# A change to a kernel

A Trainium2 kernel in Tile for eight cores. Each change is traced through the code before it is run; then its result is given, and at the end why.

## The inputs

From the reference program:

~~~python
kernel_name = 'mk_vit_tower_d1_tok_img1024_r4_cdf952'
~~~

The reference program's inputs, by name, type and shape, before any split over the cores:

~~~text
x: bfloat16 [16, 3, 256, 256]
L0_tok_scharr: bfloat16 [2, 1, 3, 3]
L0_attn_W_dq: bfloat16 [256, 64]
L0_attn_W_uq: bfloat16 [64, 256]
L0_attn_W_dkv: bfloat16 [256, 64]
L0_attn_W_uk: bfloat16 [64, 256]
L0_attn_W_uv: bfloat16 [64, 256]
L0_attn_W_o: bfloat16 [256, 256]
L0_ffn_weight: bfloat16 [256, 256]
~~~

## The kernel

This version passes the check below.

~~~python
import concourse.bass as bass
import concourse.tile as tile
from concourse import mybir
from concourse.libnrt import PhysicalAddress
from concourse.replica_groups import get_dma_mask_from_physical, logical_to_physical_core_id
F32 = mybir.dt.float32
F16 = mybir.dt.float16
BF16 = mybir.dt.bfloat16
ALU = mybir.AluOpType
ACT = mybir.ActivationFunctionType
AX = mybir.AxisListType.X
GRAY = (0.2989, 0.587, 0.114)
EPS = 1e-5
def input_shard_spec():
    return {"x": (("core_a", "core_b", "hbm"), None, None, None)}
def kernel(tc, ins, outs):
    nc = tc.nc
    x = ins["x"]
    out = outs[0]
    scharr = ins["L0_tok_scharr"]
    with (
        tc.sbuf_pool(name="const", bufs=1) as cp,
        tc.sbuf_pool(name="work", bufs=2) as wp,
        tc.sbuf_pool(name="pt", bufs=3) as ptp,
        tc.psum_pool(name="ps1", bufs=2) as ps1,
        tc.psum_pool(name="ps2", bufs=3) as ps2,
        tc.psum_pool(name="psm", bufs=1) as psm,
    ):
        with tc.manual_schedule():
            kb = cp.tile([128, 18], BF16, name="kb")
            nc.sync.dma_start(
                out=kb[:],
                in_=scharr[:, :, :, :].rearrange("e o y x -> (o e y x)").unsqueeze(0).broadcast_to([128, 18]),
            )
            X = cp.tile([128, 2, 2, 3, 256], BF16, name="X")
            Wd = cp.tile([128, 2, 2, 64], BF16, name="Wd")
            WU = cp.tile([128, 512], BF16, name="WU")
            Wo = cp.tile([128, 2, 256], BF16, name="Wo")
            Wf = cp.tile([128, 2, 256], BF16, name="Wf")
            def load_x(b):
                for r in range(2):
                    nc.sync.dma_start(
                        out=X[:, b, r],
                        in_=x[b, :, r * 128 : (r + 1) * 128, :].rearrange("c p w -> p c w"),
                    )
            load_x(0)
            nc.sync.dma_start(out=Wd[:, :, 0], in_=ins["L0_attn_W_dq"][:, :].rearrange("(t p) d -> p t d", p=128))
            nc.sync.dma_start(out=Wd[:, :, 1], in_=ins["L0_attn_W_dkv"][:, :].rearrange("(t p) d -> p t d", p=128))
            nc.sync.dma_start(out=WU[0:64, 0:256], in_=ins["L0_attn_W_uq"][:, :])
            nc.sync.dma_start(out=WU[64:128, 0:256], in_=ins["L0_attn_W_uk"][:, :])
            nc.sync.dma_start(out=WU[64:128, 256:512], in_=ins["L0_attn_W_uv"][:, :])
            load_x(1)
            nc.sync.dma_start(out=Wf[:], in_=ins["L0_ffn_weight"][:, :].rearrange("(t p) d -> p t d", p=128))
            nc.sync.dma_start(out=Wo[:], in_=ins["L0_attn_W_o"][:, :].rearrange("(t p) d -> p t d", p=128))
            warm = cp.tile([128, 1], F32, name="warm")
            nc.vector.memset(warm[:], 1.0)
            nc.scalar.activation(out=warm[:], in_=warm[:], func=ACT.Exp)
            zt = cp.tile([128, 512], BF16, name="zt")
            nc.gpsimd.memset(zt[:].bitcast(F32), 0.0)
            idf = cp.tile([128, 128], F32, name="idf")
            nc.gpsimd.memset(idf[:], 1.0)
            nc.gpsimd.affine_select(
                out=idf[:], in_=idf[:], pattern=[[1, 128]], compare_op=ALU.is_equal, fill=0.0,
                base=0, channel_multiplier=-1,
            )
            band = cp.tile([128, 3, 132], F16, name="band")
            nc.gpsimd.memset(band[:], 1.0)
            for dy in range(3):
                nc.gpsimd.affine_select(
                    out=band[:, dy], in_=band[:, dy], pattern=[[1, 132]], compare_op=ALU.is_equal,
                    fill=0.0, base=-3 + dy, channel_multiplier=-1,
                )
            G = cp.tile([128, 2, 2, 258], F16, name="G")
            nc.gpsimd.memset(G[:, :, :, 0:1], 0.0)
            nc.gpsimd.memset(G[:, :, :, 257:258], 0.0)
            T = cp.tile([128, 6, 386], F16, name="T")
            nc.vector.memset(T[:], 0.0)
            idb = cp.tile([128, 128], BF16, name="idb")
            idh = cp.tile([128, 128], F16, name="idh")
            nc.vector.tensor_copy(out=idb[:], in_=idf[:])
            nc.vector.tensor_copy(out=idh[:], in_=idf[:])
            pm = cp.tile([128, 2], F32, name="pm")
            cst = cp.tile([128, 2], F32, name="cst")
            for par in range(2):
                nc.vector.reduce_sum(
                    out=pm[:, par : par + 1], in_=idf[:].rearrange("p (j a c) -> p j a c", a=2, c=16)[:, :, par, :],
                    axis=mybir.AxisListType.XY,
                )
                nc.vector.reduce_sum(
                    out=cst[:, par : par + 1], in_=idf[:].rearrange("p (j c) -> p j c", c=32)[:, :, 16 - 16 * par], axis=AX
                )
            sel = cp.tile([128, 2, 128], F16, name="sel")
            ones = cp.tile([128, 256], F16, name="ones")
            crow = cp.tile([128, 2, 128], F16, name="crow")
            kbf = cp.tile([128, 2, 3, 3], F32, name="kbf")
            nc.vector.tensor_scalar(
                out=kbf[:].rearrange("p e y x -> p (e y x)"), in0=kb[:], scalar1=0.5, scalar2=None, op0=ALU.mult
            )
            P0 = cp.tile([128, 6, 132], F16, name="P0")
            P1 = cp.tile([128, 6, 132], F16, name="P1")
            P2 = cp.tile([128, 6, 132], F16, name="P2")
            def tap(dy, i, P, eng):
                k = kbf[:, i // 3, dy, i % 3 : i % 3 + 1]
                if eng is nc.scalar:
                    eng.activation(out=P[:, i], in_=band[:, dy], func=ACT.Copy, scale=k)
                else:
                    eng.tensor_scalar(out=P[:, i], in0=band[:, dy], scalar1=k, scalar2=None, op0=ALU.mult)
            def join_taps(e, last):
                i = slice(3 * e, 3 * e + 3)
                if last:
                    nc.vector.tensor_tensor(out=T[:, i, 128:260], in0=P0[:, i], in1=P1[:, i], op=ALU.add)
                else:
                    nc.vector.tensor_tensor(out=P1[:, i], in0=P1[:, i], in1=P2[:, i], op=ALU.add)
            t0 = [wp.tile([128, 2, 256], F32, name="t0") for b in range(2)]
            t1 = [wp.tile([128, 2, 256], F32, name="t1") for b in range(2)]
            def gray0(b, r):
                nc.scalar.mul(out=t0[b][:, r], in_=X[:, b, r, 0], mul=GRAY[0])
            def gray1(b, r):
                nc.vector.scalar_tensor_tensor(
                    out=t1[b][:, r], in0=X[:, b, r, 1], scalar=GRAY[1], in1=t0[b][:, r], op0=ALU.mult, op1=ALU.add
                )
            def gray2(b, r):
                nc.vector.scalar_tensor_tensor(
                    out=G[:, b, r, 1:257], in0=X[:, b, r, 2], scalar=GRAY[2], in1=t1[b][:, r], op0=ALU.mult,
                    op1=ALU.add,
                )
            def conv(b, gap=None):
                E = ps1.tile([128, 2, 512], F32, name="E", tag="s1")
                for e in range(2):
                    for r in range(2):
                        for dx in range(3):
                            nc.tensor.matmul(
                                E[:, r, e * 256 : e * 256 + 256], lhsT=T[:, e * 3 + dx, 130:258],
                                rhs=G[:, b, r, dx : dx + 256], start=(e == 0 and dx == 0), stop=False,
                                skip_group_check=True,
                            )
                if gap is not None:
                    gap()
                for e in range(2):
                    for dx in range(3):
                        last = e == 1 and dx == 2
                        nc.tensor.matmul(
                            E[:, 0, e * 256 : e * 256 + 256], lhsT=T[0:32, e * 3 + dx, 2:130],
                            rhs=G[0:32, b, 1, dx : dx + 256], start=False, stop=last, skip_group_check=True,
                        )
                        nc.tensor.matmul(
                            E[:, 1, e * 256 : e * 256 + 256], lhsT=T[96:128, e * 3 + dx, 258:386],
                            rhs=G[96:128, b, 0, dx : dx + 256], start=False, stop=last, skip_group_check=True,
                            tile_position=(96, 0),
                        )
                return E
            h = [cp.tile([128, 2, 256], F16, name=f"h{b}") for b in range(2)]
            hT = [None, None]
            QT, KT = [None] * 2, [None] * 2
            nhalf = cp.tile([128, 2], F32, name="nhalf")
            nc.vector.memset(nhalf[:], -0.5)
            def rstd(mv, tag):
                ve = wp.tile([128, 2], F32, name=f"ve{tag}")
                rs = wp.tile([128, 2], F32, name=f"rs{tag}")
                nc.vector.tensor_scalar(out=ve[:], in0=mv[:, :, 1], scalar1=EPS, scalar2=None, op0=ALU.add)
                nc.gpsimd.tensor_tensor(out=rs[:], in0=ve[:], in1=nhalf[:], op=ALU.pow)
                return rs
            def absolute(b, E, am, r):
                nc.scalar.activation(out=am[0][:, r], in_=E[:, r], func=ACT.Abs)
            def edge_tiles():
                return (
                    wp.tile([128, 2, 512], F16, name="a"), wp.tile([128, 2, 6], F32, name="st"),
                    wp.tile([128, 2, 2], F32, name="mv"),
                )
            def edge(b, am, r):
                nc.vector.tensor_tensor(out=h[b][:, r], in0=am[0][:, r, 0:256], in1=am[0][:, r, 256:512], op=ALU.add)
            def stat(src, am, r):
                nc.vector.bn_stats(out=am[1][:, r], in_=src[:, r])
            def aggr(am):
                for r in range(2):
                    nc.vector.bn_aggr(out=am[2][:, r], in_=am[1][:, r])
            def norm(b, am, rs):
                mv = am[2]
                hn = wp.tile([128, 2, 256], F16, name="hn")
                for r in range(2):
                    nc.vector.tensor_scalar(
                        out=hn[:, r], in0=h[b][:, r], scalar1=mv[:, r, 0:1], scalar2=rs[:, r : r + 1],
                        op0=ALU.subtract, op1=ALU.mult,
                    )
                return hn
            def transpose_h(b, hn):
                QT[b] = wp.tile([128, 2, 256], F16, name="QT")
                KT[b] = wp.tile([128, 2, 2, 256], F16, name="KT")
                hT[b] = wp.tile([128, 2, 2, 128], F16, name="hT")
                if b == 0:
                    tpt = []
                    for r in range(2):
                        tps = ps2.tile([128, 2, 128], F16, name="tps", tag="s2")
                        for t in range(2):
                            nc.tensor.transpose(tps[:, t], hn[:, r, t * 128 : (t + 1) * 128], idh[:])
                        tpt.append(tps)
                    nc.scalar.copy(out=hT[b][:, :, 0], in_=tpt[0][:])
                    nc.vector.tensor_copy(out=hT[b][:, :, 1], in_=tpt[1][:])
                else:
                    tps = ps2.tile([128, 2, 2, 128], F16, name="tps", tag="s2")
                    for r in range(2):
                        for t in range(2):
                            nc.tensor.transpose(tps[:, t, r], hn[:, r, t * 128 : (t + 1) * 128], idh[:])
                    nc.scalar.copy(out=hT[b][:], in_=tps[:])
            qkt = {}
            def project_q(b, gs, pool, tag):
                bank = pool.tile([128, 2, 256], F32, name=f"q{tag}", tag=tag)
                for g in gs:
                    qkt[b, g, 0] = bank
                    for t in range(2):
                        nc.tensor.matmul(
                            bank[:, g], lhsT=WQ[:, t, g * 128 : g * 128 + 128],
                            rhs=hT[b][:, t].rearrange("p r c -> p (r c)"), start=(t == 0), stop=(t == 1),
                        )
            def project_k(b, g, pool, tag, pars=(0, 1)):
                bank = pool.tile([128, 2, 256], F32, name=f"k{tag}", tag=tag)
                for i, par in enumerate(pars):
                    qkt[b, g, 1, par] = bank
                    o = bank[:, par]
                    nc.tensor.matmul(
                        o, lhsT=crow[:, par], rhs=ones[:], start=(i == 0), stop=False, skip_group_check=True
                    )
                    for t in range(2):
                        nc.tensor.matmul(
                            o, lhsT=WK[:, t, par, g * 128 : g * 128 + 128],
                            rhs=hT[b][:, t].rearrange("p r c -> p (r c)"), start=False, stop=(t == 1),
                            skip_group_check=True,
                        )
            def take_q(b, gs, eng=None):
                i = slice(gs[0], gs[-1] + 1)
                if eng is nc.vector:
                    eng.tensor_copy(out=QT[b][:, i], in_=qkt[b, gs[0], 0][:, i])
                else:
                    nc.scalar.copy(out=QT[b][:, i], in_=qkt[b, gs[0], 0][:, i])
            def take_k(b, g, pars=(0, 1), eng=None):
                i = slice(pars[0], pars[-1] + 1)
                if eng is nc.vector:
                    eng.tensor_copy(out=KT[b][:, g, i], in_=qkt[b, g, 1, pars[0]][:, i])
                else:
                    nc.scalar.copy(out=KT[b][:, g, i], in_=qkt[b, g, 1, pars[0]][:, i])
            def project_v(b):
                vps = ps2.tile([128, 2, 256], F32, name="vps", tag="s2")
                for r in range(2):
                    for t in range(2):
                        nc.tensor.matmul(
                            vps[:, r], lhsT=hT[b][:, t, r], rhs=WV[:, t], start=(t == 0), stop=(t == 1)
                        )
                qkt[b] = vps
            def take_v(b):
                nc.scalar.copy(out=VA[b][:, :, :, 0:16], in_=qkt[b][:].rearrange("p r (h d) -> p r h d", d=16))
            quad = lambda n: (n // 4, (n // 2) % 2, n % 2)
            s1t, s2t, mxt, r2t, ptt, ont = {}, {}, {}, {}, {}, {}
            Osb = [wp.tile([128, 2, 256], F16, name="Osb") for b in range(2)]
            def row_mm(o, lhsT, rhs, j, start, stop):
                nc.tensor.matmul(
                    o, lhsT=lhsT, rhs=rhs, start=start, stop=stop, skip_group_check=True, tile_position=(32 * j, 0)
                )
            diag = lambda ap: ap.rearrange("p (a c) -> p a c", c=128)[:, 0:3:2]
            def p1(n, half):
                b, g, par = quad(n)
                s1t[n, half] = ps1.tile([128, 2, 512], F32, name="s1", tag="s1")
                heads = [(2 * half + i, s1t[n, half][:, i, 0:384]) for i in range(2)]
                for j, o in heads:
                    rows = slice(32 * j, 32 * j + 32)
                    row_mm(diag(o), MQ[rows, 0], MK[rows], j, True, False)
                for j, o in heads:
                    rows = slice(32 * j, 32 * j + 32)
                    row_mm(o[:, 0:128], QT[b][rows, g, 0:128], KT[b][rows, g, par, 0:128], j, False, False)
                for j, o in heads:
                    rows = slice(32 * j, 32 * j + 32)
                    row_mm(o[:, 128:384], QT[b][rows, g, 128:256], KT[b][rows, g, par], j, False, True)
            def p2(n, half, wide=False):
                b, g, par = quad(n)
                if half == 0:
                    ptt[n] = ptp.tile([128, 4, 384], F16, name="PT")
                if wide:
                    s2w = ps1.tile([128, 2, 512], F32, name="s1", tag="s1")
                    heads = [(2 * half + i, s2w[:, i, 0:384]) for i in range(2)]
                else:
                    heads = [
                        (2 * half + i, ps2.tile([128, 512], F32, name="s2", tag="s2")[:, 0:384]) for i in range(2)
                    ]
                for j, o in heads:
                    rows = slice(32 * j, 32 * j + 32)
                    row_mm(diag(o), MK[rows, 0], MQ[rows], j, True, False)
                    row_mm(o[:, 0:256], KT[b][rows, g, par, 0:128], r2t[n][rows], j, False, False)
                    row_mm(o[:, 256:384], KT[b][rows, g, par, 128:256], r2t[n][rows, 128:256], j, False, True)
                s2t[n, half] = s2w[:, :, 0:384] if wide else heads
            def exps(n, half):
                if isinstance(s2t[n, half], list):
                    for j, o in s2t[n, half]:
                        nc.scalar.activation(out=ptt[n][:, j], in_=o, func=ACT.Exp, scale=64.0)
                else:
                    nc.scalar.activation(
                        out=ptt[n][:, 2 * half : 2 * half + 2], in_=s2t[n, half], func=ACT.Exp, scale=64.0
                    )
            def reduce(n, half):
                if half == 0:
                    mxt[n] = wp.tile([128, 4, 3], F32, name="mx")
                nc.vector.tensor_reduce(
                    out=mxt[n][:, 2 * half : 2 * half + 2],
                    in_=s1t[n, half][:, :, 0:384].rearrange("p s (a c) -> p s a c", c=128), axis=AX, op=ALU.max,
                    negate=True,
                )
            def negmax(n):
                c = 16 - 16 * (n % 2)
                nm = NM[n % 4]
                mx = mxt[n]
                nc.vector.tensor_copy(out=nm[:, 0, :, c], in_=mx[:, :, 0])
                nc.vector.tensor_tensor(out=nm[:, 1, :, c], in0=mx[:, :, 1], in1=mx[:, :, 2], op=ALU.min)
            def nt(n):
                b, g, par = quad(n)
                mnt = mb[:, 256:512]
                for i in range(2):
                    nc.tensor.matmul(
                        mb[:, 136:256], lhsT=zt[:, 0:128], rhs=zt[:, 0:120], start=True, stop=True,
                        skip_group_check=True,
                    )
                nc.tensor.matmul(
                    mnt, lhsT=sel[:, par], rhs=QT[b][:, g], start=True, stop=False, skip_group_check=True
                )
                for q in range(2):
                    nc.tensor.matmul(
                        mnt[:, q * 128 : q * 128 + 128], lhsT=NM[n % 4][:, q].rearrange("p a c -> p (a c)"),
                        rhs=idh[:], start=False, stop=True, skip_group_check=True,
                    )
                r2t[n] = wp.tile([128, 256], F16, name="R2")
                nc.scalar.copy(out=r2t[n][:], in_=mnt)
            def av(n):
                b, g, par = quad(n)
                PT = ptt[n]
                for j in range(4):
                    hg = g * 8 + 2 * j + par
                    nc.tensor.matmul(
                        mav[:, 0, j], lhsT=PT[:, j, 0:128], rhs=VA[b][:, 0, hg], start=True, stop=True,
                        skip_group_check=True,
                    )
                    nc.tensor.matmul(
                        mav[:, 1, j], lhsT=PT[:, j, 128:256], rhs=VA[b][:, 0, hg], start=True, stop=False,
                        skip_group_check=True,
                    )
                    nc.tensor.matmul(
                        mav[:, 1, j], lhsT=PT[:, j, 256:384], rhs=VA[b][:, 1, hg], start=False,
                        stop=True, skip_group_check=True,
                    )
            rct = {}
            def recip(n):
                rct[n] = wp.tile([128, 2, 4], F32, name="rc")
                nc.vector.reciprocal(out=rct[n][:], in_=mav[:, :, :, 16])
            def post(n):
                b, g, par = quad(n)
                if par == 0:
                    ont[n // 2] = wp.tile([128, 2, 4, 2, 16], F16, name="On")
                nc.vector.tensor_tensor(
                    out=ont[n // 2][:, :, :, par], in0=mav[:, :, :, 0:16],
                    in1=rct[n][:].unsqueeze(3).broadcast_to([128, 2, 4, 16]), op=ALU.mult,
                )
            def otrans(u):
                b, g = u // 2, u % 2
                ops = ps2.tile([128, 2, 128], F16, name="ops", tag="s2")
                for q in range(2):
                    nc.tensor.transpose(ops[:, q], ont[u][:, q].rearrange("p j a c -> p (j a c)"), idh[:])
                nc.scalar.copy(out=Osb[b][:, g], in_=ops[:].rearrange("p a c -> p (a c)"))
            Ys = [None, None]
            ppt = {}
            def wo(b, g):
                if g == 0:
                    ppt[b] = ps2.tile([128, 2, 256], F32, name="pp", tag="s2")
                for q in range(2):
                    nc.tensor.matmul(
                        ppt[b][:, q], lhsT=Osb[b][:, g, q * 128 : q * 128 + 128], rhs=Woh[:, g],
                        start=(g == 0 and q == 0), stop=(g == 1), skip_group_check=True,
                    )
            bk = [{}, {}]
            def back_tiles(b):
                v = bk[b]
                v["h2"] = wp.tile([128, 2, 256], F16, name="h2")
                v["st"] = wp.tile([128, 2, 6], F32, name="stb")
                v["mv"] = wp.tile([128, 2, 2], F32, name="mvb")
                v["ve"] = wp.tile([128, 2], F32, name="veb")
                v["rs"] = wp.tile([128, 2], F32, name="rsb")
                v["nT"] = wp.tile([128, 2, 2, 128], F16, name="nT")
                Ys[b] = wp.tile([128, 2, 256], BF16, name="Y")
            def back_h2(b, q):
                nc.vector.tensor_tensor(out=bk[b]["h2"][:, q], in0=ppt[b][:, q], in1=h[b][:, q], op=ALU.add)
            def back_t(b, q):
                tps = ps2.tile([128, 2, 128], F16, name="tps2", tag="s2")
                for t in range(2):
                    nc.tensor.transpose(tps[:, t], bk[b]["h2"][:, q, t * 128 : (t + 1) * 128], idh[:])
                nc.scalar.copy(out=bk[b]["nT"][:, :, q], in_=tps[:])
            def back_stats(b, q):
                v = bk[b]
                nc.vector.bn_stats(out=v["st"][:, q], in_=v["h2"][:, q])
                nc.vector.bn_aggr(out=v["mv"][:, q], in_=v["st"][:, q])
                nc.vector.tensor_scalar(
                    out=v["ve"][:, q : q + 1], in0=v["mv"][:, q, 1:2], scalar1=EPS, scalar2=None, op0=ALU.add
                )
                nc.gpsimd.tensor_tensor(
                    out=v["rs"][:, q : q + 1], in0=v["ve"][:, q : q + 1], in1=nhalf[:, 0:1], op=ALU.pow
                )
            def back_ffn(b, q):
                bk[b][q] = ps2.tile([128, 256], F32, name="fp", tag="s2")
                for t in range(2):
                    nc.tensor.matmul(
                        bk[b][q][:], lhsT=bk[b]["nT"][:, t, q], rhs=ST[:, t], start=(t == 0), stop=(t == 1)
                    )
            def back_y(b, q):
                v = bk[b]
                nc.vector.scalar_tensor_tensor(
                    out=Ys[b][:, q], in0=v[q][:], scalar=v["rs"][:, q : q + 1], in1=v["h2"][:, q], op0=ALU.mult,
                    op1=ALU.add,
                )
            wz = psm.tile([128, 512], F32, name="wz", tag="mb")
            def spin(n):
                for i in range(n):
                    nc.tensor.matmul(wz[:], lhsT=zt[:, 0:128], rhs=zt[:], start=True, stop=True)
            spin(12)
            for i in range(6):
                tap(1, i, P1, nc.vector)
            for i in range(4):
                tap(2, i, P2, nc.gpsimd)
            for i in range(2):
                tap(0, i, P0, nc.scalar)
            gray0(0, slice(0, 1))
            tap(0, 2, P0, nc.scalar)
            gray0(0, slice(1, 2))
            for i in range(4, 6):
                tap(2, i, P2, nc.scalar)
            for i in range(3, 6):
                tap(0, i, P0, nc.scalar)
            gray1(0, slice(0, 1))
            gray2(0, slice(0, 1))
            gray1(0, slice(1, 2))
            gray2(0, slice(1, 2))
            join_taps(0, False)
            join_taps(1, False)
            join_taps(0, True)
            join_taps(1, True)
            nc.vector.tensor_tensor(out=pm[:], in0=pm[:], in1=cst[:], op=ALU.add)
            for par in range(2):
                nc.vector.tensor_scalar(
                    out=sel[:, par], in0=idh[:], scalar1=pm[:, par : par + 1], scalar2=None, op0=ALU.mult
                )
            nc.gpsimd.memset(crow[:], 0.0)
            nc.gpsimd.memset(ones[:], 1.0)
            for par in range(2):
                nc.gpsimd.memset(
                    crow[0:1, par].rearrange("p (j c) -> p j c", c=32)[:, :, 16 - 16 * par : 17 - 16 * par], 1.0
                )
            WK = cp.tile([128, 2, 2, 256], F16, name="WK")
            nc.gpsimd.memset(WK[:].bitcast(F32), 0.0)
            mf = cp.tile([128, 2, 4, 32], BF16, name="mf")
            for side, (tail, fills) in enumerate(
                (
                    (0.0, (2.0**-49, 2.0**-16, 2.0**17, 2.0**50, 0.0)),
                    (-(2.0**70), (-(2.0**27), -(2.0**-6), -(2.0**-39), -(2.0**-72), 0.0)),
                )
            ):
                nc.gpsimd.memset(mf[:, side], tail)
                for n, fill in enumerate(fills):
                    nc.gpsimd.affine_select(
                        out=mf[:, side], in_=mf[:, side], pattern=[[0, 4], [-4, 32]], compare_op=ALU.is_ge, fill=fill,
                        base=-(4 - n), channel_multiplier=1,
                    )
            NM = [cp.tile([128, 2, 4, 32], F16, name=f"NM{i}") for i in range(4)]
            for i in range(4):
                nc.gpsimd.memset(NM[i][:].bitcast(F32), 0.0)
            VA = [cp.tile([128, 2, 16, 17], F16, name=f"VA{b}") for b in range(2)]
            for b in range(2):
                nc.gpsimd.memset(VA[b][:, :, :, 16:17], 1.0)
            tp = ps2.tile([128, 2, 128], BF16, name="tp", tag="s2")
            for t in range(2):
                nc.tensor.transpose(tp[:, t], Wd[:, t].rearrange("p a d -> p (a d)"), idb[:])
            WdT = cp.tile([128, 2, 128], BF16, name="WdT")
            nc.scalar.copy(out=WdT[:], in_=tp[:])
            WQ = cp.tile([128, 2, 256], F16, name="WQ")
            WV = cp.tile([128, 2, 256], F16, name="WV")
            E0 = conv(0)
            wq = ps2.tile([128, 2, 256], F32, name="wq", tag="s2")
            wk = [ps2.tile([128, 512], F32, name="wk", tag="s2") for t in range(2)]
            for t in range(2):
                nc.tensor.matmul(wk[t][:], lhsT=WdT[64:128, t], rhs=WU[64:128], start=True, stop=True)
            for t in range(2):
                nc.tensor.matmul(wq[:, t], lhsT=WdT[0:64, t], rhs=WU[0:64, 0:256], start=True, stop=True)
            gray0(1, slice(0, 1))
            gray0(1, slice(1, 2))
            sg0 = cp.tile([128, 2, 256], F16, name="sg0")
            sg = cp.tile([128, 2, 256], F16, name="sg")
            sgs = cp.tile([128, 2], F32, name="sgs")
            for r in range(2):
                gray1(1, slice(r, r + 1))
                gray2(1, slice(r, r + 1))
            nc.vector.tensor_scalar(out=sg0[:], in0=Wf[:], scalar1=0.0, scalar2=None, op0=ALU.is_lt)
            mps = ps2.tile([128, 2, 128], BF16, name="mps", tag="s2")
            def transpose_mask():
                for side in range(2):
                    nc.tensor.transpose(mps[:, side], mf[:, side].rearrange("p a c -> p (a c)"), idb[:])
            E1 = conv(1, transpose_mask)
            MQ = cp.tile([128, 2, 128], BF16, name="MQ")
            MK = cp.tile([128, 2, 128], BF16, name="MK")
            ST = cp.tile([128, 2, 256], F16, name="ST")
            def sign(ob):
                nc.vector.scalar_tensor_tensor(
                    out=sg[:, ob], in0=Wf[:, ob], scalar=0.0, in1=sg0[:, ob], op0=ALU.is_gt, op1=ALU.subtract,
                    accum_out=sgs[:, ob : ob + 1],
                )
            def center_sign():
                nc.vector.tensor_scalar(out=sgs[:], in0=sgs[:], scalar1=1.0 / 256.0, scalar2=None, op0=ALU.mult)
                for ob in range(2):
                    nc.vector.tensor_scalar(
                        out=sg[:, ob], in0=sg[:, ob], scalar1=sgs[:, ob : ob + 1], scalar2=None, op0=ALU.subtract
                    )
            def transpose_sign():
                sps = ps2.tile([128, 2, 2, 128], F16, name="sps", tag="s2")
                for ib in range(2):
                    for ob in range(2):
                        nc.tensor.transpose(sps[:, ib, ob], sg[:, ob, ib * 128 : (ib + 1) * 128], idh[:])
                nc.scalar.copy(out=ST[:], in_=sps[:].rearrange("p a b c -> p a (b c)"))
            am0, am1 = edge_tiles(), edge_tiles()
            for r in range(2):
                absolute(0, E0, am0, r)
            sign(0)
            heads = lambda ap: ap.rearrange("p (n a c) -> p n a c", a=2, c=16)
            for par in range(2):
                for t in range(2):
                    nc.scalar.copy(
                        out=heads(WK[:, t, par])[:, :, par], in_=heads(wk[t][:, 0:256])[:, :, par]
                    )
            for t in range(2):
                nc.scalar.copy(out=WV[:, t], in_=wk[t][:, 256:512])
            nc.scalar.mul(out=WQ[:], in_=wq[:], mul=0.25 / 64)
            edge(0, am0, 0)
            stat(h[0], am0, 0)
            edge(0, am0, 1)
            stat(h[0], am0, 1)
            aggr(am0)
            rs0 = rstd(am0[2], "a")
            nc.vector.tensor_copy(out=MQ[:], in_=mps[:, 0:1].broadcast_to([128, 2, 128]))
            nc.vector.tensor_copy(out=MK[:], in_=mps[:, 1:2].broadcast_to([128, 2, 128]))
            sign(1)
            hn0 = norm(0, am0, rs0)
            absolute(1, E1, am1, 0)
            spin(2)
            edge(1, am1, 0)
            transpose_h(0, hn0)
            absolute(1, E1, am1, 1)
            project_k(0, 0, ps2, "s2", (0,))
            project_q(0, (0,), ps2, "s2")
            project_k(0, 0, psm, "mb", (1,))
            stat(h[1], am1, 0)
            take_k(0, 0, (0,))
            take_q(0, (0,), nc.vector)
            edge(1, am1, 1)
            take_k(0, 0, (1,))
            stat(h[1], am1, 1)
            aggr(am1)
            Woh = cp.tile([128, 2, 256], F16, name="Woh")
            nc.gpsimd.tensor_copy(out=Woh[:], in_=Wo[:])
            every = [cp.tile([128, 8, 512], BF16, name=f"every{b}") for b in range(2)]
            def send(b):
                with tc.collective(
                    replica_groups=[list(range(8))], shared_outs=[every[b][:]], sems=1, alternate_barrier_sems=True
                ) as cc:
                    (sem,) = cc.sems
                    for arm in tc.SwitchCoreId([mybir.EngineType.Pool], n=128):
                        rank = arm.logical % 8
                        base = arm.logical - rank
                        dst = PhysicalAddress.from_phys(logical_to_physical_core_id(base), node_id=arm.pa.node_id)
                        if rank != 0:
                            mask = get_dma_mask_from_physical(int(arm) % 128, logical_to_physical_core_id(base))
                            cc.remote_dma(
                                every[b][:, rank], Ys[b][:].rearrange("p r w -> p (r w)"), remote_sem=sem,
                                pid=dst.pnc, routing_id=dst.rid, dma_engine_mask=mask,
                            )
                        else:
                            inc = 0
                            for o in range(1, 8):
                                m = get_dma_mask_from_physical(logical_to_physical_core_id(base + o), int(arm) % 128)
                                inc += bin(m).count("1")
                            cc.wait_entry_barrier(synchronizes=[every[b][:]])
                            cc.wait_inc(sem, inc, acquire=[every[b][:]])
            ov = out[:, :, :].rearrange("(c b) (r p) w -> b r p c w", b=2, p=128)
            def store(b):
                ev = every[b][:].rearrange("p c (r w) -> r p c w", r=2)
                yv = Ys[b][:].rearrange("p r w -> r p w")
                for r in range(2):
                    nc.sync.dma_start(out=ov[b, r, :, 0], in_=yv[r])
                for r in range(2):
                    nc.sync.dma_start(out=ov[b, r, :, 1:8], in_=ev[r, :, 1:8])
            p1(0, 0)
            p1(0, 1)
            for n in range(9):
                if n == 1:
                    mb = psm.tile([128, 512], F32, name="mb")
                    mav = mb[:, 0:136].rearrange("p (q j d) -> p q j d", q=2, j=4)
                if n >= 1:
                    nt(n - 1)
                if n == 1:
                    transpose_h(1, hn1)
                    project_k(1, 0, ps2, "s2")
                    project_q(1, (0, 1), ps2, "s2")
                    take_k(1, 0)
                    take_q(1, (0, 1))
                if n <= 7:
                    reduce(n, 0)
                if n >= 3:
                    recip(n - 3)
                    post(n - 3)
                if n <= 7:
                    reduce(n, 1)
                    negmax(n)
                if n + 1 <= 7:
                    p1(n + 1, 0)
                if n >= 2:
                    exps(n - 2, 1)
                if n >= 1:
                    p2(n - 1, 0, n == 8)
                    exps(n - 1, 0)
                if n >= 2:
                    av(n - 2)
                if n + 1 <= 7:
                    p1(n + 1, 1)
                if n >= 1:
                    p2(n - 1, 1, n == 8)
                if n == 0:
                    project_k(0, 1, ps2, "s2")
                    project_q(0, (1,), ps2, "s2")
                    project_v(0)
                    take_k(0, 1)
                    take_q(0, (1,))
                    take_v(0)
                    rs1 = rstd(am1[2], "a")
                    hn1 = norm(1, am1, rs1)
                    for b in range(2):
                        nc.gpsimd.memset(every[b][:].bitcast(F32), 0.0)
                if n == 2:
                    project_v(1)
                    take_v(1)
                    center_sign()
                if n == 3:
                    project_k(1, 1, ps2, "s2")
                    take_k(1, 1)
                if n == 4:
                    transpose_sign()
                    otrans(0)
                if n == 6:
                    otrans(1)
                if n == 7:
                    back_tiles(0)
                    wo(0, 0)
                    wo(0, 1)
                    back_h2(0, 0)
                    back_h2(0, 1)
                if n == 8:
                    back_t(0, 0)
                    back_t(0, 1)
                    back_stats(0, 0)
                    back_stats(0, 1)
                    back_ffn(0, 0)
                    back_ffn(0, 1)
                    back_y(0, 0)
                    back_y(0, 1)
                    send(0)
                    otrans(2)
            exps(7, 1)
            recip(6)
            post(6)
            av(7)
            recip(7)
            post(7)
            wo(1, 0)
            otrans(3)
            store(0)
            wo(1, 1)
            back_tiles(1)
            for q in range(2):
                back_h2(1, q)
                back_t(1, q)
                back_stats(1, q)
            for q in range(2):
                back_ffn(1, q)
                back_y(1, q)
            send(1)
            store(1)
~~~

## The check

Each version is built for the chip and then run in the instruction-level simulator with its race detector on. The run must end, and the outputs must be finite and agree with the reference within bounds. A version can fail by a data race, a semaphore race, a deadlock, NaN or inf, wrong values, a read of memory that it has not written, or a refusal by the build. The simulator fills memory that was never written with NaN and refuses most reads of bytes that still belong to an earlier tile. Tile gives a tile its slot at its first write; tiles of one tag take their slots in the order in which the code first writes them, while other ready work may be reordered; a deadlock over slots is found when the kernel is built.

## Change 1, to the kernel above

~~~diff
--- before.py
+++ after.py
@@ -311,7 +311,7 @@
             def nt(n):
                 b, g, par = quad(n)
                 mnt = mb[:, 256:512]
-                for i in range(2):
+                for i in range(4):
                     nc.tensor.matmul(
                         mb[:, 136:256], lhsT=zt[:, 0:128], rhs=zt[:, 0:120], start=True, stop=True,
                         skip_group_check=True,
@@ -595,33 +595,12 @@
                     mav = mb[:, 0:136].rearrange("p (q j d) -> p q j d", q=2, j=4)
                 if n >= 1:
                     nt(n - 1)
-                if n == 1:
-                    transpose_h(1, hn1)
-                    project_k(1, 0, ps2, "s2")
-                    project_q(1, (0, 1), ps2, "s2")
-                    take_k(1, 0)
-                    take_q(1, (0, 1))
                 if n <= 7:
                     reduce(n, 0)
-                if n >= 3:
-                    recip(n - 3)
-                    post(n - 3)
-                if n <= 7:
-                    reduce(n, 1)
-                    negmax(n)
                 if n + 1 <= 7:
                     p1(n + 1, 0)
                 if n >= 2:
-                    exps(n - 2, 1)
-                if n >= 1:
-                    p2(n - 1, 0, n == 8)
-                    exps(n - 1, 0)
-                if n >= 2:
                     av(n - 2)
-                if n + 1 <= 7:
-                    p1(n + 1, 1)
-                if n >= 1:
-                    p2(n - 1, 1, n == 8)
                 if n == 0:
                     project_k(0, 1, ps2, "s2")
                     project_q(0, (1,), ps2, "s2")
@@ -630,21 +609,45 @@
                     take_q(0, (1,))
                     take_v(0)
                     rs1 = rstd(am1[2], "a")
-                    hn1 = norm(1, am1, rs1)
                     for b in range(2):
                         nc.gpsimd.memset(every[b][:].bitcast(F32), 0.0)
+                if n >= 1:
+                    p2(n - 1, 0, n == 8)
+                    exps(n - 1, 0)
+                if n == 1:
+                    hn1 = norm(1, am1, rs1)
+                    transpose_h(1, hn1)
                 if n == 2:
+                    project_k(1, 0, ps2, "s2")
+                    take_k(1, 0)
+                    project_q(1, (0, 1), ps2, "s2")
+                    take_q(1, (0, 1))
+                if n == 4:
+                    project_k(1, 1, ps2, "s2")
+                    take_k(1, 1)
+                if n == 5:
                     project_v(1)
                     take_v(1)
+                if n == 6:
+                    otrans(0)
+                if n == 7:
+                    otrans(1)
+                if n <= 7:
+                    reduce(n, 1)
+                if n >= 2:
+                    recip(n - 2)
+                if n <= 7:
+                    negmax(n)
+                if n >= 2:
+                    post(n - 2)
+                if n + 1 <= 7:
+                    p1(n + 1, 1)
+                if n >= 1:
+                    p2(n - 1, 1, n == 8)
+                    exps(n - 1, 1)
+                if n == 3:
                     center_sign()
-                if n == 3:
-                    project_k(1, 1, ps2, "s2")
-                    take_k(1, 1)
-                if n == 4:
                     transpose_sign()
-                    otrans(0)
-                if n == 6:
-                    otrans(1)
                 if n == 7:
                     back_tiles(0)
                     wo(0, 0)
@@ -662,9 +665,6 @@
                     back_y(0, 1)
                     send(0)
                     otrans(2)
-            exps(7, 1)
-            recip(6)
-            post(6)
             av(7)
             recip(7)
             post(7)
~~~

### Trace

1. Hunks in order.
 - `nt`: the filler loop goes from 2 to 4 matmuls into `mb[:, 136:256]` (tag "mb", one bank).
 - Loop head: removes `transpose_h(1, hn1)` and the b=1 projections at n==1, the `recip(n - 3)`/`post(n - 3)` pair, the early `reduce(n, 1)`/`negmax(n)`, `exps(n - 2, 1)`, and the early `p2(n - 1, 0)`, `p1(n + 1, 1)` and `p2(n - 1, 1)`. `av(n - 2)` now follows `p1(n + 1, 0)` directly.
 - Loop middle: `p2(n-1,0)`, `exps(n-1,0)`; norm and `transpose_h` at n==1; K/Q of b=1 at n==2; `project_k(1,1)` at 4; `project_v(1)` at 5; `otrans(0)` at 6 and `otrans(1)` at 7; then `reduce(n,1)`, `recip(n-2)`, `negmax`, `post(n-2)`, `p1(n+1,1)`, `p2(n-1,1)`, `exps(n-1,1)`; sign work at 3.
 - Tail: `exps(7,1)`, `recip(6)` and `post(6)` are removed.

2. Filler matmuls. Do four `start=True` matmuls harm `mb`? They write columns 136..255; `mav` is 0..135 (2·4·17 = 136) and `mnt` is 256..511, so nothing reads those bytes. The Trainium skill's PSUM page states that `first_mm` clears bits, not data, over the whole bank × quadrants. `mav` data therefore survives, and `mnt` opens afterwards with its own `start=True`, followed directly by the two NM matmuls, with no other PE instruction between them. The sums hold.

3. Counts of moved calls. `exps(n - 1, 1)` for n = 1..8 covers 0..7, so the removed `exps(7, 1)` is covered. `recip(n - 2)`/`post(n - 2)` for n = 2..8 cover 0..6, and the tail keeps `recip(7)`/`post(7)`. `av(n - 2)` covers 0..6, and the tail has `av(7)`. Each runs exactly once.

4. Does `av` see finished probabilities? At n=2, `av(0)` reads `ptt[0]`, written by `exps(0,0)` and `exps(0,1)`, both traced at n=1. At n=8, `av(6)` reads `ptt[6]`, written at n=7. The tail `av(7)` follows both exps at n=8. PT has 3 slots: `ptt[3]` is first written at n=4, after `av(0)` at n=2. The count is comfortable.

5. `mav` lifetime. At trip n the order is `nt(n-1)`, `av(n-2)`, `recip(n-2)`, `post(n-2)`. The next writers of the bank are `nt(n)` and `av(n-1)` at n+1, traced after `post(n-2)`, so the tracked dependency holds PE until DVE has read. Can a read and a write hit the bank together? The `mnt` copy on ACT, `av` on PE and `recip` on DVE touch one tensor in one bank, and Tile serialises same-bank pairs of two engines within a tensor. Values for `av(n-2)` are also not replaced before `post`. No collision is open.

6. First reads of b=1 data.
 - `rs1` is made at n=0; `hn1 = norm(1, am1, rs1)` at n=1 stands just ahead of `transpose_h(1, hn1)`, which creates `QT[1]`, `KT[1]`, `hT[1]`.
 - K g=0 and Q for both g are taken at n=2; the first use is `p1(4,0)` at n=3.
 - K g=1 is taken at n=4; the first use is `p1(6,0)` at n=5 (`quad(6)` = (1,1,0)).
 - `take_v(1)` is at n=5; the first use is `av(4)` at n=6.
 - `nt(4)` at n=5 uses `QT[1][:, 0]`.
 Every one is written before it is read.

7. s1 slots (2). `p1(0,0)` and `p1(0,1)` hold both. At n=0 `reduce(0,0)` precedes `p1(1,0)`, and `reduce(0,1)` precedes `p1(1,1)`. A middle trip, n=4: `reduce(4,0)`, `p1(5,0)`, `reduce(4,1)`, `p1(5,1)`. Last: `p1(7,*)` is written at n=6 and reduced at n=7; at n=8 the wide `p2(7,0)` and `p2(7,1)` take those two slots. No tile waits on a reader traced after it.

8. s2 slots (3).
 - n=0: K, Q and V fill three, each taken by ACT.
 - n=1: `p2(0,0)` uses two, released by `exps(0,0)`; `tps` takes the third after `take_v(0)`; `p2(0,1)` takes two more, drained by `exps(0,1)` in the same trip.
 - n=2: p2 two, K one, Q one after an exps, p2 two.
 - n=3: p2, p2, then `sps`.
 - n=7: `ops`, p2, then `pp`, which `back_h2` on DVE drains.
 - n=8: p2 is wide and uses no s2; `tps2`, `tps2`, `fp`, `fp`, `ops` pass through three slots.
 Could ACT sit before a result that PE can only reach after a slot ACT must free? ACT's consumers are traced in PE's production order throughout, so the answer is no.

9. Cycle between PE and DVE? At n=1 DVE runs `reduce(1,0)`, the norm, `reduce(1,1)`, `negmax(1)`; PE runs `nt(0)`, `p1(2,0)`, `p2(0,0)`, transposes, `p1(2,1)`. The transposes need only the norm; `reduce(1,1)` needs `p1(1,1)` from n=0. At n≥2, `recip(n-2)` stands ahead of `negmax(n)` and waits for `av(n-2)`; that waits for `reduce(n,0)` (through `p1(n+1,0)`), which is earlier on DVE, and for exps of the previous trip. `nt(n)` needs `negmax(n)` only one trip later. All edges point backward in the text.

10. "On" slots (2), the likeliest trap, since `otrans` moved later. `ont[0]` is written at n=2 and 3, `ont[1]` at n=4 and 5. `ont[2]` is first written by `post(4)` at n=6 and needs `ont[0]` released; `otrans(0)` is in the same trip but above `post`, and reads posts 0 and 1. `ont[3]` is first written by `post(6)` at n=8; `otrans(1)` is at n=7. `wo(0,0)` and `wo(0,1)` at n=7 follow both copies into `Osb[0]`. `otrans(2)` at n=8 reads posts 4 and 5 (n=6, 7). The margin is one trip or less, yet in the right order.

11. Remaining. R2 has 2 slots: `r2t[n]` is written at n+1 and last read by `p2(n,1)` in the same trip. "mx" and "rc" live within one trip. `NM[n % 4]` is rewritten four trips later, always at the same parity column. `center_sign` at n=3 follows `sign(1)`; `ST` is first read at n=8. The memset of `every` stays at n=0, before `send(0)`. The row-tile matmuls keep one bank per j, and reuse of a bank by another row tile has a DVE or ACT read between.

12. Weighing. No fault was met: counts, first writes, slots and queue orders agree. The riskiest new access is the first write of `ont[2]` by `post(4)` at n=6, closed by `if n == 6: otrans(0)` standing above `post(n - 2)`. The forecast is that the version passes.

Verdict before the run: it passes the check (chance of passing: 91 in 100).

### Result

The version passed the check.

## Why change 1 passed

A near version read memory that it had not written, or went out of bounds:

~~~text
concourse.bass_interp.WorkerFailure: Worker process crashed during simulation: 1 (exit code 1), 2 (exit code 1), 3 (exit code 1), 4 (exit code 1), 5 (exit code 1), 6 (exit code 1), 7 (exit code 1), 8 (exit code 1)
Worker 1 raised RuntimeError: Attempt to read data for sbuf tensor QT_510 (id: 77) accessed memory that's uninitialized
(The other workers' errors are in this exception's `raised`, and on stderr.)
~~~

From that version to this one:

~~~diff
--- before.py
+++ after.py
@@ -621,13 +621,12 @@
                     project_k(1, 0, ps2, "s2")
                     take_k(1, 0)
-                if n == 3:
                     project_q(1, (0, 1), ps2, "s2")
                     take_q(1, (0, 1))
                 if n == 4:
+                    project_k(1, 1, ps2, "s2")
+                    take_k(1, 1)
+                if n == 5:
                     project_v(1)
                     take_v(1)
-                if n == 5:
-                    project_k(1, 1, ps2, "s2")
-                    take_k(1, 1)
                 if n == 6:
                     otrans(0)
~~~

The rule comes from the code: `p1(n + 1, 0)` stands near the top of a trip, so image 1's operands, whose copies stand below it, must be copied in a trip before the one that first reads them. `quad(4)` is (1, 0, 0), so `p1(4, 0)` is the first reader of `QT[1]` and `KT[1]` with g = 0, at n = 3. `quad(6)` is (1, 1, 0), so `p1(6, 0)` reads g = 1 at n = 5.

This version runs `project_q(1, (0, 1), ps2, "s2")` and `take_q(1, (0, 1))` under `if n == 2`, and `take_k(1, 1)` under `if n == 4`: each one trip ahead. V may come at n = 5, since `av(4)` first reads `VA[1]` values at n = 6.

The near version put the Q pair under `if n == 3`, below that trip's `p1(4, 0)`. The matmul is traced before any write of `QT[1]`, so no dependency on `take_q` can hold it back. The message names `QT_510` as uninitialized; it names no reader, but the only reads of `QT[1]` traced above that write are the `QT` matmuls of `p1(4, 0)`. The same version placed `take_k(1, 1)` at n = 5, below `p1(6, 0)`: the same fault on `KT[1]`, which the run stopped too early to show. The passing kernel before the change had Q at n = 1 and this K at n = 3.

On a chip. No chip run of this version is shown, and a pass in the simulator leaves that open.

The trace in hindsight. The forecast was right. Step 6 decided it: it set each copy of image 1 beside its first reader, Q and the first K at n = 2 against `p1(4,0)` at n = 3, the second K at n = 4 against `p1(6,0)` at n = 5, V at n = 5 against `av(4)` at n = 6. All of these recount correctly, and the near version breaks the first pair, by its Q, and the second. Step 12 called `ont[2]` the riskiest access; `otrans(0)` above `post(4)` does close it, though the near run failed at Q. The pass settles the slot and queue orders of steps 7 to 10 for the build. Step 8's list for n = 7 leaves out `p2(6, 0)`, whose two tiles come ahead of `ops`.

To carry over. When projections are moved between trips of a software pipeline, set each copy's trip and its place within the trip against the first reader, which may be an `n + 1` call standing above it in the same trip.
